# A change to a kernel

A Trainium2 kernel in raw Bass. Each change is traced through the code before it is run; then its result is given, and at the end why.

## The inputs

From the reference program:

~~~python
kernel_name = 'mk_gnn_preln_d1_gnn_r32_8099e9'
~~~

The reference program's inputs, by name, type and shape:

~~~text
x: float32 [50000, 128]
src: int32 [50000]
dst: int32 [50000]
edge_attr_128: float32 [50000, 128]
edge_type_8: int32 [50000]
L0_gnn_weight: float32 [2, 8, 128, 128]
L0_gnn_root: float32 [2, 128, 128]
L0_gnn_bias: float32 [2, 128]
L0_gnn_bn_gamma: float32 [2, 128]
L0_gnn_bn_beta: float32 [2, 128]
~~~

## The kernel

This version passes the check below. Parts that the changes do not touch are left out, as marked.

~~~python
import math
import concourse.bass as bass
from concourse import mybir
from contextlib import ExitStack
P = 128
FP32 = mybir.dt.float32
I32 = mybir.dt.int32
U32 = mybir.dt.uint32
BF16 = mybir.dt.bfloat16
ALU = mybir.AluOpType
ACT = mybir.ActivationFunctionType
BN_EPS = 1e-5
LN_EPS = 1e-5
def wait(eng, sem, value):
    if value > 0:
        eng.wait_ge(sem, value)
class Chain:
    def __init__(self, eng, sem):
        self.eng, self.sem, self.count = eng, sem, 0
    def mark(self, instruction):
        instruction.then_inc(self.sem, 1)
        self.count += 1
    def join(self):
        self.eng.wait_ge(self.sem, self.count)
    def link(self, instruction):
        self.mark(instruction)
        self.join()
def gnn_kernel(nc, x, src, dst, edge_attr, edge_type, weight, root, bias, gamma, beta, out):
    N, D = x.shape
    E = src.shape[0]
    L, R = weight.shape[0], weight.shape[1]
    assert D == P and edge_attr.shape == (E, D) and L == 2
    CW = 8
    F = -(-N // (P * CW)) * CW
    FE = F
    NC = F // CW
    PV = N - (P - 1) * F
    assert E == N and 0 < PV < F and PV % CW == 0
    FULL = PV // CW
    ROWS = P * (F + 2)
    PADDST = P * (F + 1)
    KEYS = (R + 1) * ROWS
    BIG = float(1 << 22)
    T = P - 1
    H = 4
    W4 = H * D
    NT = -(-E // T)
    NTP = -(-NT // P) * P
    NB = NTP // P
    NG = -(-NT // H)
    FULLB = NT // P
    assert NB == FULLB + 1 and T * (P * FULLB) + T < E
    REST = NT - FULLB * P
    ENDW = E - (T * (NT - 1) - 1)
    HB, XB, SM, OB = 14, 4, 3, 4
    SLOTS = 4
    ZW = 14 * D
    ZN = F * D // ZW
    CZ = -(-((KEYS + P) // P) // ZW)
    KEPT = 34
    ARENA = KEPT * CW * D
    def tiles(g):
        return range(g * H, min(g * H + H, NT))
    ctx = ExitStack()
    with ctx:
        def sb(name, shape, dt=FP32):
            return ctx.enter_context(nc.sbuf_tensor(name, shape, dt))
        def sem(name):
            return ctx.enter_context(nc.semaphore(name))
        def dram(name, shape):
            return nc.dram_tensor(name, shape, FP32, kind="Internal").ap()
# ... lines 72 to 79 left out
        def part(which, mem, shape, dt=FP32):
            n = math.prod(shape[1:])
            flat = mem[:, used[which]:used[which] + n]
            used[which] += n
            if dt != FP32:
                flat = flat.bitcast(dt)
            if len(shape) == 3:
                flat = flat.rearrange("p (a b) -> p a b", a=shape[1])
            if len(shape) == 4:
                flat = flat.rearrange("p (a b c) -> p a b c", a=shape[1], b=shape[2])
            return flat
        def early(shape, dt=FP32):
            return part("arena", arena, shape, dt)
        def setup(shape, dt=FP32):
            return part("chunk", chunk_mem, shape, dt)
# ... lines 95 to 97 left out
        pidx_i = sb("pidx_i", [P, 1], I32)
        w_sb = [early([P, R * D]) for l in range(L)]
        root_sb = sb("root_sb", [P, L * D])
        vec = sb("vec", [P, 6])
# ... lines 102 to 104 left out
        falls = sb("falls", [P, 1])
        zeros = early([P, ZW])
        type_i = setup([P, FE], I32)
        dst_i = setup([P, FE], I32)
# ... lines 109 to 125 left out
        places_i = setup([P, P], I32)
        same_key = setup([P, D])
        junk = setup([P, D])
        near_i = sb("near_i", [P, 2], I32)
        tails = sb("tails", [P, 2, R])
        through = sb("through", [P, 2])
        carry_in = sb("carry_in", [P, 2, R])
        row_in = setup([P, 4, P])[0:R]
        row_carry = setup([P, 2, P + 1])[0:R]
        mk_mem = early([P, 2 * R * W4])
        used["mk"] = 0
        def before_mk(shape, dt=FP32):
            return part("mk", mk_mem, shape, dt)
        tm_src = before_mk([P, NB, P + 1], I32)
        tm_dst = before_mk([P, NB, P + 1], I32)
        tm_type = before_mk([P, NB, P + 1], I32)
        tm_inv = before_mk([P, NB, P])
        srcf = before_mk([P, NB, P])
        dstf = before_mk([P, NB, P + 1])
        rank = before_mk([P, NB, P])
        step = before_mk([P, NB, P])
        inside = before_mk([P, NB, P])
        keep = before_mk([P, NB, P])
        kill = before_mk([P, NB, P])
        cont = sb("cont", [P, NB])
        src_t = early([P, NTP], U32)
        idx_t = early([P, NTP], U32)
        dst_t = early([P, NTP])
        ikey_t = early([P, NTP])
        inv_t = early([P, NTP])
        hb = early([P, HB, H, D])
        xb = early([P, XB, H, D])
        mt = early([P, 2, W4])
        rows_b = early([P, NB * P])[:, :].bitcast(BF16).rearrange("p (k b e) -> p k b e", k=2, b=NB)
        ident_b = early([P, P // 2])[:, :].bitcast(BF16)
        mk = mk_mem.rearrange("p (s r n) -> p s r n", s=2, r=R)
        sm = early([P, SM, W4])
        yb = early([P, 2, H, D])
        ob = early([P, OB, H, D])
        st6 = sb("st6", [P, CW, 6])
        mv = sb("mv", [P, CW, 2])
        ve = sb("ve", [P, CW])
        sd = sb("sd", [P, CW])
        rstd = sb("rstd", [P, 2, CW])
        nmr = sb("nmr", [P, 2, CW])
        xc = chunk_mem[:, 0:SLOTS * CW * D].rearrange("p (s c d) -> p s c d", s=SLOTS, d=D)
        ac = chunk_mem[:, SLOTS * CW * D:2 * SLOTS * CW * D].rearrange("p (s c d) -> p s c d", s=SLOTS, d=D)
        ht = sb("ht", [P, 2, CW * D])
        spare = sb("spare", [P, 2, CW * D])
        bstat = sb("bstat", [P, NC * 2, 6])
        bmv = sb("bmv", [P, 2])
        bsd = sb("bsd", [P, 1])
        bsq = sb("bsq", [P, 1])
        brs = sb("brs", [P, 1])
        mean_b = sb("mean_b", [P, 1])
        dev_b = sb("dev_b", [P, 1])
        kept = arena[:, 0:KEPT * CW * D].rearrange("p (k n) -> p k n", k=KEPT)
        assert used["arena"] <= ARENA and used["chunk"] <= 2 * SLOTS * CW * D, used
        def pb(name):
            return ctx.enter_context(nc.psum_tensor(name, [P, W4], FP32))
        ps_t = [pb("ps_t0"), pb("ps_t1")]
        ps_y = [pb("ps_y0"), pb("ps_y1")]
        ps_o = [pb("ps_o0"), pb("ps_o1")]
        ps_s = [pb("ps_s0"), pb("ps_s1")]
        ps_turn, ps_key, ps_type = ps_t[0], ps_t[1], ps_s
        pool_own = sem("pool_own")
        dve_own = sem("dve_own")
        dve_slow = sem("dve_slow")
        consts = sem("consts")
        blank = sem("blank")
        tm_in = sem("tm_in")
        idx_in = sem("idx_in")
        params_in = sem("params_in")
        counts_zero = sem("counts_zero")
        acc_zero = [sem("acc_zero0"), sem("acc_zero1")]
        flag_ps = sem("flag_ps")
        falls_ready = sem("falls_ready")
        flag_ready = sem("flag_ready")
        cols_ready = sem("cols_ready")
        cols_ps = sem("cols_ps")
        src_ready = sem("src_ready")
        idx_ready = sem("idx_ready")
        meta_ready = sem("meta_ready")
        rep_ready = sem("rep_ready")
        rep_ps = sem("rep_ps")
        types_ps = sem("types_ps")
        keys_ps = sem("keys_ps")
        tails_ready = sem("tails_ready")
        rows_ps = sem("rows_ps")
        carries_ready = sem("carries_ready")
        carries_ps = sem("carries_ps")
        keys_ready = sem("keys_ready")
        keyb_ps = sem("keyb_ps")
        keyb_read = sem("keyb_read")
        cidx_ready = sem("cidx_ready")
        counted = sem("counted")
        cnt_got = sem("cnt_got")
        inv_ready = sem("inv_ready")
        inv_out = sem("inv_out")
        tminv_in = sem("tminv_in")
        inv_ps = sem("inv_ps")
        got = [sem(f"got{s}") for s in range(HB)]
        xb_in = [sem(f"xb_in{s}") for s in range(XB)]
        scat_out = [sem(f"scat_out{s}") for s in range(OB)]
        ve_ready = sem("ve_ready")
        sd_ready = sem("sd_ready")
        rs_ready = sem("rs_ready")
        h_ready = sem("h_ready")
        t_ready = sem("t_ready")
        m_ready = sem("m_ready")
        tr_ps = sem("tr_ps")
        mk_ready = sem("mk_ready")
        s_ready = sem("s_ready")
        y_ps = sem("y_ps")
        yb_ready = sem("yb_ready")
        o_ps = sem("o_ps")
        carried = sem("carried")
        ob_ready = sem("ob_ready")
        xc_in = [sem(f"xc_in{s}") for s in range(SLOTS)]
        ac_in = [sem(f"ac_in{s}") for s in range(SLOTS)]
        nve_ready = sem("nve_ready")
        nsd_ready = sem("nsd_ready")
        nrs_ready = sem("nrs_ready")
        nh_ready = sem("nh_ready")
        hT_ps = sem("hT_ps")
        hT_ready = sem("hT_ready")
        own_ps = sem("own_ps")
        sum_ready = sem("sum_ready")
        h1_out = [sem(f"h1_out{s}") for s in range(SLOTS)]
        sT_ps = sem("sT_ps")
        stat_read = sem("stat_read")
        keep_ready = sem("keep_ready")
        spill_out = [sem("spill_out0"), sem("spill_out1")]
        spill_in = [sem("spill_in0"), sem("spill_in1")]
# ... lines 260 to 270 left out
        def row_dma(eng, tile, a, c, semaphore, load):
            n = P if c < FULL else P - 1
            far = bass.AP(a.tensor, c * CW * D, [[F * D, n], [1, CW * D]]).rearrange("p (c d) -> p c d", d=D)
            for lo, hi in ((0, 112), (112, n)):
                o, i = (tile[lo:hi], far[lo:hi]) if load else (far[lo:hi], tile[lo:hi])
                eng.dma_start(o, i).then_inc(semaphore, 16)
        def table_dma(eng, tile, a, c, semaphore, load):
            far = bass.AP(a.tensor, c * CW * D, [[F * D, P], [1, CW * D]])
            near = tile.rearrange("p c d -> p (c d)")
            o, i = (near, far) if load else (far, near)
            eng.dma_start(o, i).then_inc(semaphore, 16)
        def slot_uses(gg, ring):
            return gg // ring + 1
        def tiles_done(gg, ring):
            return sum(len(tiles(k % NG)) for k in range(gg % ring, gg + 1, ring))
        def chunk_uses(c):
            return c // SLOTS + 1
        def xb_parts(g):
            ts = tiles(g)
            a, w = ts[0], len(ts)
            if g == 0:
                return [(1, 113, 0, 1, 0), (113, P, 0, 1, 112), (0, P, 1, w - 1, T - 1)]
            if ts[-1] == NT - 1:
                return [(0, P, a, w - 1, T * a - 1), (0, ENDW, NT - 1, 1, T * (NT - 1) - 1)]
            return [(0, P, a, w, T * a - 1)]
        def xb_count(gg):
            return 16 * sum(len(xb_parts(k % NG)) for k in range(gg % XB, gg + 1, XB))
        @block.sync
        def _(sp):
# ... lines 300 to 317 left out
            def edge_rows(g, l):
                gg = l * NG + g
                wait(sp, t_ready, gg - XB + 1)
                for lo, hi, t, w, e in xb_parts(g):
                    j = t - g * H
                    far = bass.AP(edge_attr.tensor, e * D, [[D, hi - lo], [T * D, w], [1, D]])
                    sp.dma_start(xb[lo:hi, gg % XB, j:j + w, :], far).then_inc(xb_in[gg % XB], 16)
# ... lines 325 to 332 left out
            for l in range(L):
# ... lines 334 to 339 left out
                for s in range(OB):
                    last = max(k for k in range((l + 1) * NG) if k % OB == s)
                    sp.wait_ge(scat_out[s], 16 * tiles_done(last, OB))
                if l == 0:
                    for c in range(NC):
                        s = c % SLOTS
                        wait(sp, hT_ps, c - SLOTS + 1)
                        row_dma(sp, xc[:, s, :, :], x, c, xc_in[s], True)
                        wait(sp, sT_ps, c - SLOTS + 1)
                        wait(sp, h1_out[s], 16 * (c // SLOTS))
                        table_dma(sp, ac[:, s, :, :], acc[0], c, ac_in[s], True)
                else:
                    for s in range(SLOTS):
                        last = max(k for k in range(NC) if k % SLOTS == s)
                        sp.wait_ge(h1_out[s], 16 * chunk_uses(last))
                    for c in range(NC):
                        s = c % SLOTS
                        wait(sp, hT_ps, NC + c - SLOTS + 1)
                        table_dma(sp, xc[:, s, :, :], h1_tab, c, xc_in[s], True)
                        wait(sp, sT_ps, NC + c - SLOTS + 1)
                        table_dma(sp, ac[:, s, :, :], acc[1], c, ac_in[s], True)
            sp.wait_ge(hT_ps, 2 * NC)
            for c in range(NC):
                s = c % SLOTS
                wait(sp, f_out[s], 32 * (c // SLOTS))
                row_dma(sp, xc[:, s, :, :], x, c, x_in[s], True)
                if c >= KEPT:
                    k = c - KEPT
# ... lines 368 to 373 left out
            for s in range(SLOTS):
                last = max(k for k in range(NC) if k % SLOTS == s)
                sp.wait_ge(f_out[s], 32 * chunk_uses(last))
        @block.gpsimd
        def _(pool):
# ... lines 379 to 381 left out
            gp.affine_select(out=ident[:, :], in_=ident[:, :], compare_op=ALU.not_equal, fill=1.0, base=0,
                             pattern=[[-1, P]], channel_multiplier=1).then_inc(consts, 1)
            own.link(gp.memset(rank_w[:, :], float(2 * P + 1)))
            gp.affine_select(out=rank_w[:, :], in_=rank_w[:, :], compare_op=ALU.is_gt, fill=1.0, base=0,
                             pattern=[[-1, P]], channel_multiplier=1).then_inc(consts, 1)
            gp.iota(places_i[:, :], pattern=[[-1, P]], base=P, channel_multiplier=0).then_inc(consts, 1)
            gp.iota(pidx_i[:, :], pattern=[[0, 1]], base=0, channel_multiplier=1).then_inc(consts, 1)
            def at(ap):
                return bass.IndirectOffsetOnAxis(ap=ap, axis=0)
            def gather(g, t, l):
                gg = l * NG + g
                if t == g * H:
                    wait(pool, tr_ps, gg - HB + 1)
                pool.indirect_dma_start(out=hb[:, gg % HB, t - g * H, :], out_offset=None, in_=(x, h1_tab)[l],
                                        in_offset=at(src_t[:, t:t + 1])).then_inc(got[gg % HB], 16)
            def scatter(g, t, l, add):
                gg = l * NG + g
                if t == g * H:
                    pool.wait_ge(ob_ready, gg + 1)
                how = {"compute_op": ALU.add} if add else {}
                pool.indirect_dma_start(out=acc[l], out_offset=at(idx_t[:, t:t + 1]), in_=ob[:, gg % OB, t - g * H, :],
                                        in_offset=None, bounds_check=N - 1, oob_is_err=False, **how).then_inc(scat_out[gg % OB], 16)
            def scatter_alone(g, t, l):
                gg = l * NG + g
                j = t - g * H
                if j > 0:
                    pool.wait_ge(scat_out[gg % OB], 16 * (tiles_done(gg, OB) - len(tiles(g)) + j))
                elif gg > 0:
                    pool.wait_ge(scat_out[(gg - 1) % OB], 16 * tiles_done(gg - 1, OB))
                scatter(g, t, l, True)
            pool.wait_ge(src_ready, 1)
            for g in range(HB):
                for t in tiles(g):
                    gather(g, t, 0)
            def layers(put):
                for l in range(L):
# ... lines 418 to 420 left out
                    else:
                        for s in range(SLOTS):
                            last = max(k for k in range(NC) if k % SLOTS == s)
                            pool.wait_ge(h1_out[s], 16 * chunk_uses(last))
                        for g in range(HB):
                            for t in tiles(g):
# ... lines 427 to 436 left out
            with pool.If(unsorted > 0):
                pool.wait_ge(cidx_ready, 1)
                pool.wait_ge(counts_zero, 16 * CZ)
                for j in range(FE):
                    wait(pool, counted, 16 * j)
                    pool.indirect_dma_start(out=key_count, out_offset=at(add_i[:, j:j + 1]), in_=in_tile[:, j:j + 1],
                                            in_offset=None, compute_op=ALU.add).then_inc(counted, 16)
# ... lines 444 to 448 left out
            with pool.Else():
                layers(lambda g, t, l: scatter(g, t, l, False))
        @block.vector
        def _(dve):
# ... lines 453 to 476 left out
            own.link(v.tensor_tensor_reduce(out=kill[:, :, 1:P], in0=dstf[:, :, 0:T], in1=dstf[:, :, 1:P], scale=1.0, scalar=0.0,
                                            op0=ALU.subtract, op1=ALU.max, accum_out=falls[:, 0:1]))
            own.link(v.tensor_scalar(falls[:, :], falls[:, :], 0.0, None, ALU.is_gt))
            dve.sem_inc(falls_ready, 1)
# ... lines 481 to 485 left out
            v.tensor_copy(rows_b[:, 0, :, 0:1], rank[:, :, T:P])
            own.link(v.tensor_tensor(cont[:, :].unsqueeze(2), dstf[:, :, P:P + 1], dstf[:, :, T:P], ALU.is_equal))
            for b in range(NB):
                own.mark(v.tensor_scalar(kill[:, b, :], dstf[:, b, 0:P], dstf[:, b, T:P], cont[:, b:b + 1], ALU.is_equal, ALU.mult))
# ... lines 490 to 499 left out
            v.tensor_copy(ikey_t[:, :], ps_o[0][:, :])
            own.link(v.tensor_scalar(idx_t[:, :], ps_y[0][:, :], BIG, None, ALU.add))
            dve.wait_ge(consts, 4)
            v.tensor_copy(ident_b[:, :], ident[:, :])
# ... lines 504 to 514 left out
            def scan(to, same, add, initial, way):
                return v.tensor_tensor_scan(to[:, way], same[:, way], add[:, way], initial, ALU.mult, ALU.add)
# ... lines 517 to 519 left out
            for r in range(R):
                own.link(v.tensor_scalar(eq[:, :], type_f[:, :], float(r), None, ALU.is_equal))
                for w, (same, way, end) in enumerate(ways):
                    own.link(scan(run[:, :], same, eq[:, :], 0.0, way))
# ... lines 524 to 526 left out
            dve.wait_ge(rows_ps, 1)
            own.link(v.tensor_copy(row_in[:, :, :].rearrange("r k p -> r (k p)"), ps_y[1][0:R, :]))
            own.link(scan(row_carry[:, 0, 1:P + 1], row_in[:, 2, :], row_in[:, 0, :], 0.0, slice(None)))
            own.link(scan(row_carry[:, 1, 0:P], row_in[:, 3, :], row_in[:, 1, :], 0.0, slice(None, None, -1)))
# ... lines 531 to 534 left out
            for r in range(R):
                own.link(v.tensor_scalar(eq[:, :], type_f[:, :], float(r), None, ALU.is_equal))
                for w, (same, way, end) in enumerate(ways):
                    own.link(scan(run[:, :], same, eq[:, :], carry_in[:, w, r:r + 1], way))
# ... lines 539 to 542 left out
            with dve.If(unsorted > 0):
                slow = Chain(dve, dve_slow)
                slow.link(v.scalar_tensor_tensor(key[:, :], type_f[:, :], float(ROWS), dst_f, ALU.mult, ALU.add))
                slow.link(v.tensor_copy(key_i[:, :], key[:, :]))
                dve.sem_inc(keys_ready, 1)
                def over_equal(col, weights, how, val, n):
                    dve.wait_ge(keyb_ps, n + 1)
                    slow.link(v.tensor_scalar(same_key[:, :], ps_t[n % 2][:, 0:D], col, None, ALU.is_equal))
                    dve.sem_inc(keyb_read, 1)
                    slow.link(v.tensor_tensor_reduce(out=junk[:, :], in0=same_key[:, :], in1=weights[:, :], scale=1.0, scalar=0.0,
                                                     op0=ALU.mult, op1=how, accum_out=val))
                for j in range(FE):
                    over_equal(key[:, j:j + 1], rank_w, ALU.add, in_tile[:, j:j + 1], j)
                slow.link(v.tensor_scalar(eq[:, :], in_tile[:, :], float(2 * P), None, ALU.is_lt))
                slow.link(v.tensor_scalar(tmp[:, 0:1], pidx[:, 0:1], float(KEYS), None, ALU.add))
                slow.link(v.tensor_scalar(run[:, :], key[:, :], tmp[:, 0:1], None, ALU.subtract))
                slow.link(v.tensor_tensor(run[:, :], run[:, :], eq[:, :], ALU.mult))
                slow.link(v.tensor_scalar(run[:, :], run[:, :], tmp[:, 0:1], None, ALU.add))
                v.tensor_copy(add_i[:, :], run[:, :]).then_inc(cidx_ready, 1)
                for t in range(NTP):
                    over_equal(dst_t[:, t:t + 1], places, ALU.max, ikey_t[:, t:t + 1], FE + t)
                dve.sem_inc(rep_ready, 1)
                firsts = keep[:, :, :].rearrange("p b t -> p (b t)")
                slow.link(v.tensor_scalar(firsts, ikey_t[:, :], pidx[:, 0:1], float(P), ALU.add, ALU.is_equal))
                slow.link(v.scalar_tensor_tensor(firsts, dst_t[:, :], -BIG, firsts, ALU.add, ALU.mult))
                slow.link(v.tensor_scalar(idx_t[:, :], firsts, BIG, None, ALU.add))
                dve.wait_ge(rep_ps, 1)
                slow.link(v.tensor_copy(rows_b[:, 0, :, :].rearrange("p b e -> p (b e)"), ps_y[0][:, :]))
                slow.link(v.memset(ikey_t[0:1, :], -1.0))
                dve.wait_ge(cnt_got, 16 * FE)
            dve.sem_inc(idx_ready, 1)
            dve.sem_inc(meta_ready, 1)
            own.link(v.tensor_scalar(total[:, :], total[:, :], 1.0, None, ALU.max))
            v.reciprocal(inv[:, :], total[:, :]).then_inc(inv_ready, 1)
            dve.wait_ge(inv_ps, 1)
            own.link(v.tensor_copy(inv_t[:, :], ps_y[0][:, :]))
            own.link(v.memset(inv_t[0:1, :], 1.0))
            def flat(ap):
                return ap.rearrange("p c d -> p (c d)")
            def group_stats(g):
                dve.wait_ge(got[g % HB], 16 * tiles_done(g, HB))
                w = len(tiles(g))
                for j in range(w):
                    own.mark(v.bn_stats(st6[:, j, :], hb[:, g % HB, j, :]))
                own.join()
                for j in range(w):
                    own.mark(v.bn_aggr(mv[:, j, :], st6[:, j, :]))
                own.join()
                v.tensor_scalar(ve[:, 0:w], mv[:, 0:w, 1], LN_EPS, None, ALU.add).then_inc(ve_ready, 1)
            def group_scales(g):
                w = len(tiles(g))
                wait(dve, h_ready, g - 1)
                dve.wait_ge(sd_ready, g + 1)
                own.link(v.reciprocal(rstd[:, g % 2, 0:w], sd[:, 0:w]))
                v.scalar_tensor_tensor(nmr[:, g % 2, 0:w], mv[:, 0:w, 0], -1.0, rstd[:, g % 2, 0:w],
                                       ALU.mult, ALU.mult).then_inc(rs_ready, 1)
            def edge_sum(g, l):
                gg = l * NG + g
                w = len(tiles(g))
                h4 = hb[:, gg % HB, 0:w, :]
                x4 = xb[:, gg % XB, 0:w, :]
                if l == 0:
                    dve.wait_ge(h_ready, g + 1)
                    dve.wait_ge(xb_in[gg % XB], xb_count(gg))
                    v.tensor_tensor(flat(h4), flat(h4), flat(x4), ALU.add).then_inc(t_ready, 1)
                else:
                    dve.wait_ge(got[gg % HB], 16 * tiles_done(gg, HB))
                    own.link(v.tensor_tensor(h4, h4, bn_b[:, 0, :].unsqueeze(1).to_broadcast([P, w, D]), ALU.mult))
                    own.link(v.tensor_tensor(h4, h4, bn_b[:, 1, :].unsqueeze(1).to_broadcast([P, w, D]), ALU.add))
                    dve.wait_ge(xb_in[gg % XB], xb_count(gg))
                    v.scalar_tensor_tensor(flat(h4), flat(h4), 0.0, flat(x4), ALU.max, ALU.add).then_inc(t_ready, 1)
            def by_type(g, l):
                gg = l * NG + g
                n = len(tiles(g)) * D
                dve.wait_ge(types_ps, gg + 1)
                dve.wait_ge(m_ready, gg + 1)
                wait(dve, y_ps, gg - 1)
                for r in range(R):
                    ins = v.scalar_tensor_tensor(mk[:, gg % 2, r, 0:n], ps_type[gg % 2][:, 0:n], float(r), mt[:, gg % 2, 0:n],
                                                 ALU.is_equal, ALU.mult)
                ins.then_inc(mk_ready, 1)
            def same_node(g, l):
                gg = l * NG + g
                if gg >= SM:
                    k = gg - SM
                    dve.wait_ge(o_ps, (k // NG) * NT + tiles(k % NG)[-1] + 1)
                dve.wait_ge(keys_ps, gg + 1)
                for t in tiles(g):
                    c = slice((t - g * H) * D, (t - g * H + 1) * D)
                    ins = v.tensor_scalar(sm[:, gg % SM, c], ps_key[:, c], ikey_t[:, t:t + 1], inv_t[:, t:t + 1],
                                          ALU.is_equal, ALU.mult)
                ins.then_inc(s_ready, 1)
            for l in range(L):
                for i in range(-3, NG):
                    if l == 0 and i + 3 < NG:
                        group_stats(i + 3)
                    if i >= 0:
                        by_type(i, l)
                    if l == 0 and i + 3 < NG:
                        group_scales(i + 3)
                    if 0 <= i + 2 < NG:
                        edge_sum(i + 2, l)
                    if i >= 0:
                        same_node(i, l)
                def row_stats(c):
                    s = c % SLOTS
                    dve.wait_ge(xc_in[s], 32 * chunk_uses(c))
                    for j in range(CW):
                        own.mark(v.bn_stats(st6[:, j, :], xc[:, s, j, :]))
                    own.join()
                    for j in range(CW):
                        own.mark(v.bn_aggr(mv[:, j, :], st6[:, j, :]))
                    own.join()
                    v.tensor_scalar(ve[:, :], mv[:, :, 1], LN_EPS, None, ALU.add).then_inc(nve_ready, 1)
                def row_scales(c):
                    wait(dve, nh_ready, c - 1)
                    dve.wait_ge(nsd_ready, c + 1)
                    own.link(v.reciprocal(rstd[:, c % 2, :], sd[:, :]))
                    v.scalar_tensor_tensor(nmr[:, c % 2, :], mv[:, :, 0], -1.0, rstd[:, c % 2, :], ALU.mult, ALU.mult).then_inc(nrs_ready, 1)
                def add_own(c, l=l):
                    s = c % SLOTS
                    cc = l * NC + c
                    dve.wait_ge(ac_in[s], 16 * (l * chunk_uses(NC - 1 - (NC - 1 - s) % SLOTS) + chunk_uses(c)))
                    for q in range(2):
                        dve.wait_ge(own_ps, 2 * cc + q + 1)
                        rows = flat(ac[:, s, q * H:q * H + H, :])
                        v.tensor_tensor(rows, rows, ps_o[q][:, :], ALU.add).then_inc(sum_ready, 1)
                def features(c):
                    n = P if c < FULL else P - 1
                    for q in range(2):
                        if l == 0:
                            dve.wait_ge(sT_ps, c + 1)
                            rows = ps_s[q][:, :]
                        else:
                            dve.wait_ge(keep_ready, 2 * c + q + 1)
                            rows = (kept[:, c, :] if c < KEPT else spare[:, (c - KEPT) % 2, :])[:, q * W4:(q + 1) * W4]
                        ins = v.bn_stats(bstat[:, 2 * c + q, :], rows.rearrange("p (w d) -> p w d", d=D)[:, :, 0:n])
                        ins.then_inc(stat_read, 1)
                for c in range(NC + 4):
                    if l == 0 and c < NC:
# ... lines 683 to 687 left out
                    if c >= 4:
                        features(c - 4)
                dve.wait_ge(params_in, 16 * 5 * L)
                dve.wait_ge(stat_read, 2 * NC * (l + 1))
                own.link(v.bn_aggr(bmv[:, :], bstat[:, :, :].rearrange("p n k -> p (n k)")))
                v.tensor_scalar(bsd[:, :], bmv[:, 1:2], BN_EPS, None, ALU.add).then_inc(bn_var, 1)
                own.link(v.tensor_tensor(mean_b[:, :], bmv[:, 0:1], vec[:, 3 * l:3 * l + 1], ALU.add))
                own.link(v.tensor_tensor(dev_b[:, :], vec[:, 3 * l:3 * l + 1], mean_b[:, :], ALU.subtract))
                dve.wait_ge(bn_sd, l + 1)
                own.link(v.reciprocal(brs[:, :], bsq[:, :]))
# ... lines 698 to 712 left out
        def _(act):
            a_ = nc.scalar
            act.wait_ge(blank, 2)
            for a in range(ZN):
                act.dma_start(bass.AP(acc[0].tensor, a * ZW, [[F * D, P], [1, ZW]]), zeros[:, :]).then_inc(acc_zero[0], 16)
                if a == 0:
                    for l in range(L):
                        with nc.allow_non_contiguous_dma(reason="single columns, once"):
                            for k, p in enumerate((bias, gamma, beta)):
                                act.dma_start(vec[:, 3 * l + k:3 * l + k + 1],
                                              p[l, :].rearrange("(d u) -> d u", u=1)).then_inc(params_in, 16)
                        act.dma_start(w_sb[l][:, :].rearrange("d (r o) -> d r o", r=R),
                                      weight[l].rearrange("r d o -> d r o")).then_inc(params_in, 16)
                        act.dma_start(root_sb[:, l * D:(l + 1) * D], root[l]).then_inc(params_in, 16)
                    act.dma_start(bass.AP(inv_tab.tensor, 0, [[1, 1], [1, 1]]), zeros[0:1, 0:1]).then_inc(inv_out, 16)
            n = (KEYS + P) // P
            counts = key_count.rearrange("(p c) u -> p (c u)", p=P)
            for a in range(0, n, ZW):
                b = min(n, a + ZW)
                act.dma_start(counts[:, a:b], zeros[:, 0:b - a]).then_inc(counts_zero, 16)
            def root_of(g):
                w = len(tiles(g))
                act.wait_ge(ve_ready, g + 1)
                a_.activation(sd[:, 0:w], ve[:, 0:w], ACT.Sqrt).then_inc(sd_ready, 1)
            def normalised(g):
                act.wait_ge(rs_ready, g + 1)
                for j in range(len(tiles(g))):
                    row = hb[:, g % HB, j, :]
                    ins = a_.activation(row, row, ACT.Relu, scale=rstd[:, g % 2, j:j + 1], bias=nmr[:, g % 2, j:j + 1])
                ins.then_inc(h_ready, 1)
            def message(g, l):
                gg = l * NG + g
                n = len(tiles(g)) * D
                act.wait_ge(tr_ps, gg + 1)
                wait(act, mk_ready, gg - 1)
                a_.activation(mt[:, gg % 2, 0:n], ps_turn[:, 0:n], ACT.Relu).then_inc(m_ready, 1)
            def products_out(g, l):
                gg = l * NG + g
                w = len(tiles(g))
                act.wait_ge(y_ps, gg + 1)
                if gg >= 2:
                    act.wait_ge(o_ps, ((gg - 2) // NG) * NT + tiles((gg - 2) % NG)[-1] + 1)
                a_.activation(yb[:, gg % 2, 0:w, :].rearrange("p w d -> p (w d)"), ps_y[gg % 2][:, 0:w * D],
                              ACT.Copy).then_inc(yb_ready, 1)
            def carry(g, j, l):
                t = g * H + j
                if t >= NT - 1:
                    return
                gg = l * NG + g
                n = l * NG + (t + 1) // H
                act.wait_ge(o_ps, l * NT + t + 1)
                act.wait_ge(yb_ready, n + 1)
                a_.activation(yb[0:1, n % 2, (t + 1) % H, :], ps_o[gg % 2][0:1, j * D:(j + 1) * D], ACT.Copy).then_inc(carried, 1)
            def sums_out(g, l):
                gg = l * NG + g
                w = len(tiles(g))
                act.wait_ge(o_ps, l * NT + tiles(g)[-1] + 1)
                if gg >= OB:
                    act.wait_ge(scat_out[gg % OB], 16 * tiles_done(gg - OB, OB))
                a_.activation(ob[:, gg % OB, 0:w, :].rearrange("p w d -> p (w d)"), ps_o[gg % 2][:, 0:w * D],
                              ACT.Copy).then_inc(ob_ready, 1)
            for l in range(L):
                for i in range(-3, NG + 2):
                    if 0 <= i - 2:
                        carry(i - 2, 0, l)
                    if 0 <= i + 1 < NG:
                        message(i + 1, l)
                    if 0 <= i - 2:
# ... lines 781 to 792 left out
                def own_rows(c, l=l):
                    cc = l * NC + c
                    for q in range(2):
                        act.wait_ge(hT_ps, cc + 1)
                        wait(act, own_ps, 2 * (cc - 2) + q + 1)
                        part_ = ht[:, c % 2, q * W4:(q + 1) * W4]
                        if l == 0:
                            ins = a_.activation(part_, ps_t[q][:, :], ACT.Copy)
                        else:
                            ins = a_.activation(part_, ps_t[q][:, :], ACT.Relu, scale=bn_col[:, 0, 0:1], bias=bn_col[:, 0, 1:2])
                        ins.then_inc(hT_ready, 1)
                def rows_scaled(c):
                    s = c % SLOTS
                    act.wait_ge(nrs_ready, c + 1)
                    for j in range(CW):
                        row = xc[:, s, j, :]
                        ins = a_.activation(row, row, ACT.Relu, scale=rstd[:, c % 2, j:j + 1], bias=nmr[:, c % 2, j:j + 1])
                    ins.then_inc(nh_ready, 1)
                def store_sums(c):
                    s = c % SLOTS
                    act.wait_ge(sum_ready, 2 * c + 2)
                    table_dma(act, ac[:, s, :, :], h1_tab, c, h1_out[s], False)
                def keep_sums(c):
                    for q in range(2):
                        act.wait_ge(sT_ps, NC + c + 1)
                        if c < KEPT:
                            to = kept[:, c, q * W4:(q + 1) * W4]
                        else:
                            if c - KEPT >= 2:
                                act.wait_ge(spill_out[(c - KEPT) % 2], 16 * ((c - KEPT) // 2))
                                act.wait_ge(stat_read, 2 * NC + 2 * (c - 2) + q + 1)
                            to = spare[:, (c - KEPT) % 2, q * W4:(q + 1) * W4]
                        a_.activation(to, ps_s[q][:, :], ACT.Copy).then_inc(keep_ready, 1)
                    if c >= KEPT:
                        act.wait_ge(keep_ready, 2 * c + 2)
                        act.dma_start(spill[:, (c - KEPT) * CW * D:(c - KEPT + 1) * CW * D], spare[:, (c - KEPT) % 2, :]).then_inc(
                            spill_out[(c - KEPT) % 2], 16)
                for c in range(NC + 3):
                    if l == 0:
                        if c < NC:
                            act.wait_ge(nve_ready, c + 1)
                            a_.activation(sd[:, :], ve[:, :], ACT.Sqrt).then_inc(nsd_ready, 1)
                        if 0 <= c - 1 < NC:
                            own_rows(c - 1)
# ... lines 837 to 845 left out
                act.wait_ge(bn_var, l + 1)
                a_.activation(bsq[:, :], bsd[:, :], ACT.Sqrt).then_inc(bn_sd, 1)
            act.wait_ge(bn_ready, 2)
            for c in range(NC + 1):
                if c < NC:
# ... lines 851 to 854 left out
                    for q in range(2):
                        part_ = sums[:, q * W4:(q + 1) * W4]
                        a_.activation(part_, part_, ACT.Identity, scale=bn_col[:, 1, 0:1], bias=bn_col[:, 1, 1:2]).then_inc(aff_ready, 1)
                if c >= 1:
                    s = (c - 1) % SLOTS
                    act.wait_ge(f_ready, 2 * c)
                    row_dma(act, xc[:, s, :, :], out, c - 1, f_out[s], False)
        @block.tensor
        def _(pe):
            te = nc.tensor
            def on_all(to, col):
                return te.matmul(to, col.to_broadcast([P, P]), ident[:, :], start=True, stop=True)
            def cols(bank, of):
                for b in range(NB):
                    last = te.transpose(bank[:, b * P:(b + 1) * P], of[:, b, 0:P], ident[:, :])
                return last
            pe.wait_ge(consts, 4)
            pe.wait_ge(cols_ready, 1)
            cols(ps_t[0], srcf)
            cols(ps_t[1], dstf).then_inc(cols_ps, 1)
            pe.wait_ge(falls_ready, 1)
            te.matmul(ps_s[0][:, 0:1], ones[:, :], falls[:, :], start=True, stop=True).then_inc(flag_ps, 1)
            pe.wait_ge(cols_ready, 2)
            cols(ps_o[0], rank)
            cols(ps_y[0], keep).then_inc(cols_ps, 1)
            pe.wait_ge(tails_ready, 1)
            for w in range(2):
                te.matmul(ps_y[1][0:R, w * P:(w + 1) * P], tails[:, w, :], ident[:, :], start=True, stop=True)
                last = te.matmul(ps_y[1][0:R, (2 + w) * P:(3 + w) * P], through[:, w:w + 1].to_broadcast([P, R]), ident[:, :],
                                 start=True, stop=True)
            last.then_inc(rows_ps, 1)
            pe.wait_ge(carries_ready, 1)
            for w in range(2):
                last = te.matmul(ps_s[1][:, w * R:(w + 1) * R], row_carry[:, w, w:w + P], ident[0:R, 0:R], start=True, stop=True)
            last.then_inc(carries_ps, 1)
            pe.wait_ge(flag_ready, 1)
            unsorted = pe.value_load(flag_i[0:1, 0:1], min_val=0, max_val=1)
            with pe.If(unsorted > 0):
                pe.wait_ge(keys_ready, 1)
                for n in range(FE + NTP):
                    wait(pe, keyb_read, n - 1)
                    col = key[:, n:n + 1] if n < FE else dst_t[:, n - FE:n - FE + 1]
                    on_all(ps_t[n % 2][:, 0:D], col).then_inc(keyb_ps, 1)
                pe.wait_ge(keyb_read, FE + NTP)
                pe.wait_ge(rep_ready, 1)
                cols(ps_y[0], ikey_t[:, :].rearrange("p (b t) -> p b t", b=NB)).then_inc(rep_ps, 1)
            pe.wait_ge(tminv_in, 32)
            cols(ps_y[0], tm_inv).then_inc(inv_ps, 1)
            pe.wait_ge(params_in, 16 * 5 * L)
            pe.wait_ge(meta_ready, 1)
            def turn(g, l):
                gg = l * NG + g
                pe.wait_ge(t_ready, gg + 1)
                wait(pe, m_ready, gg)
                for j in range(len(tiles(g))):
                    last = te.transpose(ps_turn[:, j * D:(j + 1) * D], hb[:, gg % HB, j, :], ident[:, :])
                last.then_inc(tr_ps, 1)
            def spread(bank, k, g):
                for t in tiles(g):
                    j = t - g * H
                    last = te.matmul(bank[:, j * D:(j + 1) * D], ident_b[:, t % P:t % P + 1].to_broadcast([P, P]),
                                     rows_b[:, k, t // P, :], start=True, stop=True)
                return last
            def types(g, l):
                gg = l * NG + g
                wait(pe, mk_ready, gg - 1)
                spread(ps_type[gg % 2], 1, g).then_inc(types_ps, 1)
            def keys(g, l):
                gg = l * NG + g
                wait(pe, s_ready, gg)
                spread(ps_key, 0, g).then_inc(keys_ps, 1)
            def products(g, j, l):
                gg = l * NG + g
                if j >= len(tiles(g)):
                    return
                c = slice(j * D, (j + 1) * D)
                if j == 0:
                    pe.wait_ge(mk_ready, gg + 1)
                    wait(pe, yb_ready, gg - 1)
                for r in range(R):
                    last = te.matmul(ps_y[gg % 2][:, c], mk[:, gg % 2, r, c], w_sb[l][:, r * D:(r + 1) * D],
                                     start=r == 0, stop=r == R - 1)
                if j == len(tiles(g)) - 1:
                    last.then_inc(y_ps, 1)
            def node_sums(g, j, l):
                gg = l * NG + g
                t = g * H + j
                if j >= len(tiles(g)):
                    return
                c = slice(j * D, (j + 1) * D)
                if j == 0:
                    pe.wait_ge(yb_ready, gg + 1)
                    pe.wait_ge(s_ready, gg + 1)
                    wait(pe, ob_ready, gg - 1)
                if t > 0:
                    pe.wait_ge(carried, l * (NT - 1) + t)
                te.matmul(ps_o[gg % 2][:, c], sm[:, gg % SM, c], yb[:, gg % 2, j, :], start=True, stop=True).then_inc(o_ps, 1)
            for l in range(L):
                for i in range(-2, NG + 1):
                    for j in range(H):
                        if 0 <= i < NG:
                            products(i, j, l)
                        if j == min(1, len(tiles(i)) - 1 if 0 <= i < NG else 1) and 0 <= i + 2 < NG:
                            types(i + 2, l)
                            turn(i + 2, l)
                        if j == min(2, len(tiles(i)) - 1 if 0 <= i < NG else 2) and 0 <= i + 1 < NG:
                            keys(i + 1, l)
                        if i >= 1:
                            node_sums(i - 1, j, l)
                def rows_turned(c, l=l):
                    cc = l * NC + c
                    s = c % SLOTS
                    if l == 0:
                        pe.wait_ge(nh_ready, c + 1)
                    else:
                        pe.wait_ge(xc_in[s], 32 * chunk_uses(NC - 1 - (NC - 1 - s) % SLOTS) + 16 * chunk_uses(c))
                    wait(pe, hT_ready, 2 * cc)
                    for j in range(CW):
                        last = te.transpose(ps_t[j // H][:, (j % H) * D:(j % H + 1) * D], xc[:, s, j, :], ident[:, :])
                    last.then_inc(hT_ps, 1)
                def own_product(c, l=l):
                    cc = l * NC + c
                    for q in range(2):
                        pe.wait_ge(hT_ready, 2 * cc + q + 1)
                        wait(pe, sum_ready, 2 * (cc - 1) + q + 1)
                        for j in range(H):
                            k = (q * H + j) * D
                            last = te.matmul(ps_o[q][:, j * D:(j + 1) * D], ht[:, c % 2, k:k + D], root_sb[:, l * D:(l + 1) * D],
                                             start=True, stop=True)
                        last.then_inc(own_ps, 1)
                def sums_turned(c, l=l):
                    cc = l * NC + c
                    s = c % SLOTS
                    pe.wait_ge(sum_ready, 2 * cc + 2)
                    if l == 0:
                        wait(pe, stat_read, 2 * c)
                    else:
                        pe.wait_ge(stat_read, 2 * NC)
                        wait(pe, keep_ready, 2 * c)
                    for j in range(CW):
                        last = te.transpose(ps_s[j // H][:, (j % H) * D:(j % H + 1) * D], ac[:, s, j, :], ident[:, :])
                    last.then_inc(sT_ps, 1)
                for c in range(NC + 3):
                    if l == 1 and c < NC:
# ... lines 999 to 1005 left out
                if l == 0:
                    pe.wait_ge(bn_ready, 1)
                    for k in range(2):
                        last = on_all(ps_o[0][:, k * D:(k + 1) * D], bn_col[:, 0, k:k + 1])
                    last.then_inc(bnb_ps, 1)
                    pe.wait_ge(bnb_ready, 1)
            for c in range(NC):
                k = c - KEPT
                sums = kept[:, c, :] if k < 0 else spare[:, k % 2, :]
                for q in range(2):
                    pe.wait_ge(aff_ready, 2 * c + q + 1)
                    wait(pe, f_ready, 2 * (c - 1) + q + 1)
                    for j in range(H):
                        a = (q * H + j) * D
                        last = te.transpose(ps_t[q][:, j * D:(j + 1) * D], sums[:, a:a + D], ident[:, :])
                    last.then_inc(fT_ps, 1)
_INS = ['x', 'src', 'dst', 'edge_attr_128', 'edge_type_8', 'L0_gnn_weight', 'L0_gnn_root', 'L0_gnn_bias',
        'L0_gnn_bn_gamma', 'L0_gnn_bn_beta']
def kernel(**inputs):
# ... lines 1025 to 1027 left out
    from concourse.bass_utils import run_bass_kernel_spmd as _run
    nc = _bacc.Bacc("TRN2", target_bir_lowering=False, num_devices=1)
    arrays, args = {}, []
    for name in _INS:
        a = _np.ascontiguousarray(inputs[name])
        arrays[f"in_{name}_dram"] = a
        args.append(nc.dram_tensor(f"in_{name}_dram", a.shape, _mybir.dt.from_np(a.dtype), kind="ExternalInput").ap())
    out = nc.dram_tensor("out_0_dram", inputs["x"].shape, _mybir.dt.float32, kind="ExternalOutput").ap()
# ... lines 1036 to 1039 left out
~~~

## The check

Each version is built for the chip and then run in the instruction-level simulator with its race detector on. The run must end, and the outputs must be finite and agree with the reference within bounds. A version can fail by a data race, a semaphore race, a deadlock, NaN or inf, wrong values, a read of memory that it has not written, or a refusal by the build. The simulator fills memory that was never written with NaN and refuses most reads of bytes that still belong to an earlier tile. The race detector takes semaphore waits and drains, with what follows from them, as order. Queue order serves between TensorE's matmuls and transposes, except in the row-tile case below; on another engine it does not order a compute instruction's write after an earlier compute instruction's read, whatever the distance. It also counts as data races, when nothing orders them, two engines on one PSUM bank and 32-partition quadrant, reads included; two matmuls from different row tiles of one tiling mode into one bank and quadrant; and two Pool instructions in which different Q7 cores both read or both write the same 16 partitions, the cores being counted from each operand's start partition. A wait on an engine's compute instruction covers its earlier compute instructions. Most reads of SBUF or PSUM bytes last written under another tensor's name are refused, padding included.

## Change 1, to the kernel above

~~~diff
--- before.py
+++ after.py
@@ -224,6 +224,7 @@
         inv_out = sem("inv_out")
         tminv_in = sem("tminv_in")
         inv_ps = sem("inv_ps")
+        w_ready = sem("w_ready")
         got = [sem(f"got{s}") for s in range(HB)]
         xb_in = [sem(f"xb_in{s}") for s in range(XB)]
         scat_out = [sem(f"scat_out{s}") for s in range(OB)]
@@ -577,6 +578,11 @@
             dve.wait_ge(inv_ps, 1)
             own.link(v.tensor_copy(inv_t[:, :], ps_y[0][:, :]))
             own.link(v.memset(inv_t[0:1, :], 1.0))
+            dve.wait_ge(params_in, 16 * 5 * L)
+            for l in range(L):
+                ws = w_sb[l][:, 0:(R - 1) * D].rearrange("p (r o) -> p r o", o=D)
+                ins = v.tensor_tensor(ws, ws, w_sb[l][:, (R - 1) * D:R * D].unsqueeze(1).to_broadcast([P, R - 1, D]), ALU.subtract)
+            ins.then_inc(w_ready, 1)
             def flat(ap):
                 return ap.rearrange("p c d -> p (c d)")
             def group_stats(g):
@@ -617,7 +623,7 @@
                 dve.wait_ge(types_ps, gg + 1)
                 dve.wait_ge(m_ready, gg + 1)
                 wait(dve, y_ps, gg - 1)
-                for r in range(R):
+                for r in range(R - 1):
                     ins = v.scalar_tensor_tensor(mk[:, gg % 2, r, 0:n], ps_type[gg % 2][:, 0:n], float(r), mt[:, gg % 2, 0:n],
                                                  ALU.is_equal, ALU.mult)
                 ins.then_inc(mk_ready, 1)
@@ -744,7 +750,7 @@
                 gg = l * NG + g
                 n = len(tiles(g)) * D
                 act.wait_ge(tr_ps, gg + 1)
-                wait(act, mk_ready, gg - 1)
+                wait(act, y_ps, gg - 1)
                 a_.activation(mt[:, gg % 2, 0:n], ps_turn[:, 0:n], ACT.Relu).then_inc(m_ready, 1)
             def products_out(g, l):
                 gg = l * NG + g
@@ -902,6 +908,7 @@
             cols(ps_y[0], tm_inv).then_inc(inv_ps, 1)
             pe.wait_ge(params_in, 16 * 5 * L)
             pe.wait_ge(meta_ready, 1)
+            pe.wait_ge(w_ready, 1)
             def turn(g, l):
                 gg = l * NG + g
                 pe.wait_ge(t_ready, gg + 1)
@@ -931,9 +938,9 @@
                 if j == 0:
                     pe.wait_ge(mk_ready, gg + 1)
                     wait(pe, yb_ready, gg - 1)
-                for r in range(R):
-                    last = te.matmul(ps_y[gg % 2][:, c], mk[:, gg % 2, r, c], w_sb[l][:, r * D:(r + 1) * D],
-                                     start=r == 0, stop=r == R - 1)
+                for r in range(R - 1):
+                    te.matmul(ps_y[gg % 2][:, c], mk[:, gg % 2, r, c], w_sb[l][:, r * D:(r + 1) * D], start=r == 0, stop=False)
+                last = te.matmul(ps_y[gg % 2][:, c], mt[:, gg % 2, c], w_sb[l][:, (R - 1) * D:R * D], start=False, stop=True)
                 if j == len(tiles(g)) - 1:
                     last.then_inc(y_ps, 1)
             def node_sums(g, j, l):
~~~

### Trace

1. Hunks in order.
 - A new semaphore `w_ready`.
 - DVE, after `inv_t`: waits `params_in` at 16 * 5 * L, then subtracts block R-1 of `w_sb[l]` from blocks 0..R-2 in place, and increments `w_ready`.
 - `by_type`: the loop over `mk[:, gg % 2, r, 0:n]` drops r = R-1.
 - `message` on ACT: the wait before the write of `mt[:, gg % 2]` changes from `mk_ready` to `y_ps`, same value gg-1.
 - PE setup: a wait on `w_ready` at 1.
 - `products`: R-1 matmuls from `mk`, then one with `mt[:, gg % 2, c]` as stationary operand and the unchanged block R-1, into `ps_y[gg % 2][:, c]`.

2. Weight subtraction. `params_in` gets 16 from three `vec` columns, one `w_sb` and one `root_sb` load per layer: 5 * 2 * 16 = 160, exactly the awaited `16 * 5 * L`. So both weights have landed. The output covers columns 0..(R-1)*D-1, and the broadcast operand covers the last D columns, so nothing overlaps across blocks. In-place elements align one to one. All operands are fp32 SBUF starting at partition 0, so the two inputs share a quadrant. The second instruction carries `w_ready`, and a wait on it covers the first, since a wait on an engine's compute instruction covers its earlier compute instructions. PE waits `w_ready` before any `products`. No fault here.

3. Can the setup waits form a cycle? PE increments `inv_ps` before waiting on `params_in`, `meta_ready` and `w_ready`. DVE needs `inv_ps` before the subtraction, and `meta_ready` comes earlier on DVE. ACT issues the parameter loads near its start, after `blank`. Every link points backwards, so this part runs through.

4. Algebra. For a type r below R-1 the sum gives m(W_r - W_last) + m W_last = m W_r; for type R-1 only the last matmul contributes. A lane whose type is none of 0..R-1 would now get m W_last in place of 0. Whether any padding lane has such a type, and whether that reaches an output through the lane's key, above all for lane 0 of tile 0, depends on setup in lines left out, so this stays undecided. The accumulation group is start at r = 0, then `start=False` for the others including the `mt` matmul, in one column range of one bank. The Trainium skill's PSUM page has the first matmul clear the bits and the rest add, and groups for successive j finish before the next begins, so the sums hold.

5. Reads of `mt` by PE. Writer: ACT in `message`, increment `m_ready`. DVE `by_type` waits `m_ready` gg+1, then increments `mk_ready`; PE waits `mk_ready` gg+1 at j = 0. The write is thus ordered before the PE read through DVE. Columns are limited to `tiles(g)` on both sides, so no unwritten column is read.

6. Reuse of `mt`. `message(g)` overwrites the slot of gg-2. `y_ps` at gg-1 means products of group gg-2 finished; PE had waited `mk_ready` gg-1 before those, so the DVE readers are finished too. As a data ordering the new wait is sufficient. Does the wait, however, always get its increment?

7. What PE must do before `y_ps` of group gg-2. Take ACT iteration i = 2, l = 0. The printed order is `carry(i - 2, 0, l)`, that is carry(0,0), then `message(i + 1, l)`, that is message(3), which now waits `y_ps` >= 2. The second increment comes from products(1, 3), because `if j == len(tiles(g)) - 1: last.then_inc(y_ps, 1)` and group 1 has H = 4 tiles (NG is well above 14, as HB groups are gathered ahead).

8. PE iteration i = 1 by hand:
 - j = 0: products(1,0), node_sums(0,0) (t = 0, no `carried` wait).
 - j = 1: products(1,1), types(3), turn(3), node_sums(0,1), which waits `carried` >= 1.
 - j = 2: products(1,2), keys(2), node_sums(0,2), which waits `carried` >= 2.
 - j = 3: products(1,3), increment `y_ps` to 2, node_sums(0,3).
 So `y_ps` = 2 lies behind `carried` >= 2 in PE's stream.

9. Who brings `carried` to 2? carry(0,0) brings 1; carry(0,1) brings 2. The body after `message` is partly left out, so could carry(0,1) stand before message(3)? carry(0,1) waits `o_ps` >= 2, which node_sums(0,1) raises, and that needs `carried` >= 1 from carry(0,0). On ACT's in-order stream carry(0,1) placed ahead of carry(0,0) would block itself, so it has to come later. carry(0,0) is called in iteration 2 as the first statement and message(3) is the very next one. Therefore carry(0,1) is issued after message(3), whatever the hidden lines hold.

10. The cycle. ACT stands at message(3) for `y_ps` >= 2. PE stands at node_sums(0,2) for `carried` >= 2, ahead of products(1,3). ACT would raise `carried` only after message(3). Neither can move.

11. Did the old wait have the same tie? `mk_ready` >= 2 came from by_type(1) on DVE, which needs types(1), m of group 1 and `y_ps` gg-1 = 0, so no wait at all. PE's progress past node_sums(0,2) was not involved. The cycle is new with this hunk.

12. Do earlier trips stop sooner? i = -1: message(0) waits nothing; i = 0: message(1) waits `y_ps` >= 0, nothing; i = 1: message(2) waits `y_ps` >= 1, products(0) in PE iteration 0, where node_sums are not yet called (`if i >= 1`). It needs mk of group 0, hence m of group 0, given at i = -1. turn(2) in PE iteration 0 needs m of group 1, given at i = 0. That trip passes, so message(3) is the first block.

13. Weighing. The padding-lane values are uncertain and would matter only at the end of a run. The ACT–PE cycle at group 3 of the first layer holds on every schedule, since both queues wait in program order. The forecast is a deadlock.

Verdict before the run: it deadlocks (chance of passing: 3 in 100).

### Result

The version deadlocked.

~~~text
DeadlockException: Deadlock detected!
simulate(): machine quiescent with 43 timeline(s) still parked — deadlock:
  core 0 I-103: parked on SemWait { wait: SyncWait { sync_type: semaphore, id: 164, ant_name: Some("t_ready"), wait_mode: sem_ge_imm, wait_value: Some(5), wait_reg: None }, receive_overhead_ns: 0 }
  core 0 I-20727: parked on SemWait { wait: SyncWait { sync_type: semaphore, id: 161, ant_name: Some("sd_ready"), wait_mode: sem_ge_imm, wait_value: Some(6), wait_reg: None }, receive_overhead_ns: 7 }
  core 0 I-28883: parked on SemWait { wait: SyncWait { sync_type: semaphore, id: 169, ant_name: Some("y_ps"), wait_mode: sem_ge_imm, wait_value: Some(2), wait_reg: None }, receive_overhead_ns: 8 }
  core 0 I-37406: parked on SemWait { wait: SyncWait { sync_type: semaphore, id: 172, ant_name: Some("carried"), wait_mode: sem_ge_imm, wait_value: Some(2), wait_reg: None }, receive_overhead_ns: 29 }
[cut]
~~~

## Trying a fix

Step 10 already found this cycle: I-28883, parked on `y_ps` at 2, is ACT's message(3), and I-37406, parked on `carried` at 2, is PE's node_sums(0,2). A third `mt` slot lets message(3) require only products(0), using `mk` space that the change freed.

~~~diff
--- before.py
+++ after.py
@@ -133,5 +133,5 @@
         row_in = setup([P, 4, P])[0:R]
         row_carry = setup([P, 2, P + 1])[0:R]
-        mk_mem = early([P, 2 * R * W4])
+        mk_mem = early([P, (2 * R + 1) * W4])
         used["mk"] = 0
         def before_mk(shape, dt=FP32):
@@ -156,8 +156,8 @@
         hb = early([P, HB, H, D])
         xb = early([P, XB, H, D])
-        mt = early([P, 2, W4])
+        mt = mk_mem[:, 2 * (R - 1) * W4:(2 * R + 1) * W4].rearrange("p (s n) -> p s n", s=3)
         rows_b = early([P, NB * P])[:, :].bitcast(BF16).rearrange("p (k b e) -> p k b e", k=2, b=NB)
         ident_b = early([P, P // 2])[:, :].bitcast(BF16)
-        mk = mk_mem.rearrange("p (s r n) -> p s r n", s=2, r=R)
+        mk = mk_mem[:, 0:2 * (R - 1) * W4].rearrange("p (s r n) -> p s r n", s=2, r=R - 1)
         sm = early([P, SM, W4])
         yb = early([P, 2, H, D])
@@ -625,5 +625,5 @@
                 wait(dve, y_ps, gg - 1)
                 for r in range(R - 1):
-                    ins = v.scalar_tensor_tensor(mk[:, gg % 2, r, 0:n], ps_type[gg % 2][:, 0:n], float(r), mt[:, gg % 2, 0:n],
+                    ins = v.scalar_tensor_tensor(mk[:, gg % 2, r, 0:n], ps_type[gg % 2][:, 0:n], float(r), mt[:, gg % 3, 0:n],
                                                  ALU.is_equal, ALU.mult)
                 ins.then_inc(mk_ready, 1)
@@ -751,6 +751,6 @@
                 n = len(tiles(g)) * D
                 act.wait_ge(tr_ps, gg + 1)
-                wait(act, y_ps, gg - 1)
-                a_.activation(mt[:, gg % 2, 0:n], ps_turn[:, 0:n], ACT.Relu).then_inc(m_ready, 1)
+                wait(act, y_ps, gg - 2)
+                a_.activation(mt[:, gg % 3, 0:n], ps_turn[:, 0:n], ACT.Relu).then_inc(m_ready, 1)
             def products_out(g, l):
                 gg = l * NG + g
@@ -941,5 +941,5 @@
                 for r in range(R - 1):
                     te.matmul(ps_y[gg % 2][:, c], mk[:, gg % 2, r, c], w_sb[l][:, r * D:(r + 1) * D], start=r == 0, stop=False)
-                last = te.matmul(ps_y[gg % 2][:, c], mt[:, gg % 2, c], w_sb[l][:, (R - 1) * D:R * D], start=False, stop=True)
+                last = te.matmul(ps_y[gg % 2][:, c], mt[:, gg % 3, c], w_sb[l][:, (R - 1) * D:R * D], start=False, stop=True)
                 if j == len(tiles(g)) - 1:
                     last.then_inc(y_ps, 1)
~~~

With three slots, message(g) needs products(g-3). PE issues these before turn(g), whose `tr_ps` message(g) already awaits, so the wait adds no cycle. `mk` gives up two blocks of W4, so the arena total falls by W4. Setup tiles may share bytes with `mt`, but its first write follows PE's setup and `t_ready`. The main risk left is step 4's: a padding lane whose type is none of 0..R-1 would now carry m W_last, which its hidden key must keep out of the sums. Chance of passing: 83 in 100.

The patched version passed the check.

The run confirms that the cycle is gone and, for these inputs, that the padding lanes of step 4 do no harm; the patched version was not run on a chip. The patch cures the fault and keeps the whole change. The third slot costs no extra arena space, as `mk` no longer needs its last type block. No run tested the move of `mt` into `mk_mem` apart from the third slot.

## Why change 1 failed

The deciding rule is the code's program order per queue: a wait can never be met if the awaited engine, before its increment, needs an instruction that stands behind that wait in the waiting engine's own queue. Before the change, `wait(act, mk_ready, gg - 1)` was protected because by_type(1) needs nothing from products(1). A chip would hang too: the Trainium skill's page on debugging hangs lists an unsatisfiable set of semaphore waits among the usual causes of a hang.

The trace in hindsight. Steps 7 to 10 decided it, and they hold. Step 9 dealt with the left-out ACT lines by argument, not by guess. Step 7's "NG is well above 14" rests on no printed value of NG, and the cycle needs only a fourth group. Step 4 left the padding lanes open; the patched version keeps the same weight subtraction and last `mt` matmul, so its pass settles that for these inputs.

To carry over. When a buffer gains a later reader and its writer's wait is moved to that reader's semaphore, trace whether the increment sits behind another wait that the writing engine itself must satisfy later in its queue. Where it does, the wait can close a cycle even though it orders the data correctly.
